# A change to a kernel

A Trainium2 kernel in raw Bass. Each change is traced through the code before it is run; then its result is given, and at the end why.

## The inputs

From the reference program:

~~~python
kernel_name = 'mk_flamingo_gated_d1_seqx_r4_4e5f4d'
~~~

The reference program's inputs, by name, type and shape:

~~~text
x: float32 [8, 256, 512]
ctx_2048: float32 [8, 256, 512]
mask_BxS2_bk0: bool [8, 256]
g_xattn: float32 [1]
g_ffn: float32 [1]
L0_ffn_w_router: float32 [8, 512]
L0_ffn_w_gate: float32 [8, 192, 512]
L0_ffn_w_up: float32 [8, 192, 512]
L0_ffn_w_down: float32 [8, 512, 192]
~~~

## The kernel

This version passes the check below. Parts that the changes do not touch are left out, as marked.

~~~python
import concourse.bass as bass
from concourse import mybir
from concourse.alu_op_type import AluOpType as ALU
from contextlib import ExitStack, nullcontext
B, S, D = 8, 256, 512
T = B * S
E, I = 8, 192
NTK = 16
NT = 39
NTP = 40
NF = 2 * T // 128
KC = 4
DW = 520
NB = 5
# ... lines 15 to 32 stand in the diff
    AX = mybir.AxisListType
    x2s = nc.dram_tensor("x2s", [ROWS, DW], fp32, kind="Internal").ap()
    ctx = ExitStack()
    with ctx:
        def sb(name, shape, dt=fp32, where=None):
            return (where or ctx).enter_context(nc.sbuf_tensor(name, shape, dt))
        def pb(name):
            return ctx.enter_context(nc.psum_tensor(name, [128, 512], fp32))
        def sem(name):
            return ctx.enter_context(nc.semaphore(name))
        WGh = sb("WGh", [128, E, KC, 2 * I], f32r)
        WGl = sb("WGl", [128, E, KC, 2 * I], f32r)
        WD1h = sb("WD1h", [128, E, D], f32r)
        WD1l = sb("WD1l", [128, E, D], f32r)
        WD2 = sb("WD2", [128, E, D], f32r)
        WGhf = WGh[:].rearrange("p e k c -> p (e k c)")
        WGlf = WGl[:].rearrange("p e k c -> p (e k c)")
        CS = sb("CS", [128, 525])
        ident = CS[:, 0:128]
        io128 = CS[:, 128:256]
# ... lines 53 to 60 left out
        io40 = CS[:, 342:382]
# ... lines 62 to 65 left out
        tri = CB[:, 0:128]
        onesb = CB[:, 128:256]
# ... lines 68 to 73 stand in the diff
        nb2 = sb("nb2", [128, 16])
        mv1 = sb("mv1", [128, 16, 2])
        mv2 = sb("mv2", [128, 16, 2])
        st = sb("st", [128, 2, 6])
        nmx = sb("nmx", [128, 16])
        rsum = sb("rsum", [128, 16])
        rinv = sb("rinv", [128, 16])
        GB = sb("GB", [128, 10])
# ... lines 82 to 85 left out
        IXI = sb("IXI", [128, NTP], i32)
        ER = sb("ER", [1, NTP], i32)
# ... lines 88 to 95 stand in the diff
        CX = sb("CX", [128, 2, 2, DW], where=a)
        XL = sb("XL", [128, D], where=a)
        XLT = sb("XLT", [128, 2, KC, 128], where=a)
        P = sb("P", [128, 2, S], where=a)
        PT = sb("PT", [128, 2, 2, 128], where=a)
# ... lines 101 to 109 stand in the diff
        mb = sb("mb", [128, S + E], bf16, where=a)
        gr = sb("gr", [B, 2], where=a)
        gt = sb("gt", [B, 2], where=a)
        va = sb("va", [B, 1], where=a)
        gv = sb("gv", [B, 10], where=a)
# ... lines 115 to 124 left out
        Qi = sb("Qi", [128, 2, 2], i32, where=a)
        rr = sb("rr", [128, 2, 2], where=a)
        nti = sb("nti", [128, E], i32, where=a)
        ntf = sb("ntf", [128, E], where=a)
# ... lines 129 to 136 left out
        zz = P[:, 0, 0:NTP]
# ... lines 138 to 140 left out
        XG = sb("XG", [128, NX, DW], where=b_)
# ... lines 142 to 150 left out
        YT = sb("YT", [128, NB, D], where=b_)
# ... lines 152 to 155 left out
        PC, PTB = pb("PC"), pb("PTB")
        SC = [S0, S1]
        HV = DW // 2
        V0 = 512 - HV
        CW = PC[:, 16:32]
# ... lines 161 to 165 left out
        s_x = [sem(f"s_xb{i}") for i in range(NXT)]
        s_ct = [sem(f"s_ct{i}") for i in range(2)]
        s_cx = [sem(f"s_cx{i}") for i in range(2)]
        s_ws = [sem(f"s_ws{i}") for i in range(NST)]
# ... lines 170 to 177 left out
        s_st1 = sem("s_st1")
# ... lines 179 to 184 left out
        s_sc = sem("s_sc")
        s_mx = sem("s_mx")
# ... lines 187 to 189 left out
        s_pv = sem("s_pv")
        s_x2 = sem("s_x2")
# ... lines 192 to 197 stand in the diff
        s_wrc = sem("s_wrc")
        s_cwp = sem("s_cwp")
        s_cw = sem("s_cw")
# ... lines 201 to 208 left out
        s_cb = sem("s_cb")
        s_oh = sem("s_oh")
# ... lines 211 to 216 stand in the diff
        s_cnt = sem("s_cnt")
        s_tsb = sem("s_tsb")
# ... lines 219 to 238 left out
        s_cj = sem("s_cj")
        s_y = sem("s_y")
# ... lines 241 to 247 stand in the diff
                c = slice(1536 * e + 512 * n, 1536 * e + 512 * n + 512)
                return wgu[3 * e + n], WGlf[:, c].bitcast(fp32), WGhf[:, c], WGlf[:, c]
            if n == 4:
# ... lines 251 to 261 stand in the diff
        def _(sp):
            def loadx(k):
                if k >= NXT:
                    sp.wait_ge(s_so[(k - NXT) % 4], 16 * ((k - NXT) // 4 + 1))
                    sp.wait_ge(s_y2, k - NXT + 1)
                sp.dma_start(X[:, k % NXT, :], x[k // 2][:, k % 2, :]).then_inc(s_x[k % NXT], 16)
            def loadct(b):
                if b >= 2:
                    sp.wait_ge(s_sc, 2 * (b - 1))
                sp.dma_start(CT[:, b % 2, :, 0:S], ctxt[b]).then_inc(s_ct[b % 2], 16)
            def loadcx(b):
                if b >= 2:
                    sp.wait_ge(s_pv, 2 * (b - 1))
                sp.dma_start(CX[:, b % 2, :, 0:D], ctxn[b]).then_inc(s_cx[b % 2], 16)
# ... lines 276 to 283 stand in the diff
            sp.dma_start(mrow[:], mask).then_inc(s_m, 16)
            sp.dma_start(gr[:, :], gates).then_inc(s_m, 16)
            sp.dma_start(CB[:, :], cstb).then_inc(s_cb2, 16)
            sp.dma_start(WR[:, :, :], wr).then_inc(s_cb2, 16)
# ... lines 288 to 294 left out
            for u in units(1):
                loadw(u)
            for k in range(4, NXT):
                loadx(k)
            sp.wait_ge(s_z, 1)
            for i in range(NB):
                r = slice(T + 128 * i, T + 128 * i + 128)
                sp.dma_start(x2s[r, :], Z).then_inc(s_zd, 16)
                sp.dma_start(out[r, :], Z[:, 0:D]).then_inc(s_zd, 16)
            for s in range(STEPS + 2):
                if s % 2 == 1 and 2 <= (s + 1) // 2 < B:
                    loadct((s + 1) // 2)
                if s % 2 == 0 and 2 <= s // 2 < B:
                    loadcx(s // 2)
                if NXT <= s + 3 < NTK:
# ... lines 310 to 318 stand in the diff
                    sp.dma_start(rows(x2s, k)[:, 0:D], Y2[:, k % 2, :]).then_inc(s_sy[k % 2], 16)
                k = s - 3
# ... lines 321 to 331 stand in the diff
            pool.wait_ge(s_c, 16)
            last = [None]
# ... lines 334 to 336 left out
            def rstd(mv, k, rs, s_in, s_out):
                last[0] = (s_out, k + 1)
                pool.wait_ge(s_in, k + 1)
                pool.tensor_tensor(out=rs[:, k:k + 1], in0=mv[:, k, 1:2], in1=mhalf, op=ALU.pow).then_inc(s_out, 1)
            def lo(u):
                pool.wait_ge(s_wh, u + 1)
                _, raw, hi, low = wunit(u)
                half = part(u)[1] == 4
                p = slice(64, 128) if half else slice(0, 128)
                if half:
                    settle()
                pool.tensor_tensor(out=low, in0=raw[p], in1=hi[p].bitcast(fp32), op=ALU.subtract).then_inc(s_wl, 1)
                last[0] = (s_wl, u + 1)
                if half:
                    settle()
# ... lines 352 to 364 stand in the diff
            pool.wait_ge(s_zd, 32 * NB)
            pool.wait_ge(s_sy[0], 16 * 8)
# ... lines 367 to 381 left out
            def fence(j):
                with pool.If((turns[(j - 1) // 13] & (1 << (j - 1) % 13)) != 0):
# ... lines 384 to 387 left out
            turns = [pool.value_load(TN[0:1, g:g + 1], min_val=0, max_val=(1 << 13) - 1) for g in range(3)]
            live = tiles_of(pool)
            for j in range(NT):
                with lives(pool, live, j):
# ... lines 392 to 394 left out
                    pool.indirect_dma_start(out=out, out_offset=bass.IndirectOffsetOnAxis(ap=IXI[:, j:j + 1], axis=0),
                                            in_=YT[:, j % NB, :], in_offset=None, compute_op=ALU.add)\
# ... lines 397 to 404 stand in the diff
                    pool.wait_ge(s_add[j % NB], 16 * (j // NB + 1))
            for j in range(NT - NX, NT):
                with lives(pool, live, j - NX):
                    pool.wait_ge(s_g[j % NX], 16 * (j // NX + 1))
        @block.scalar
        def _(act):
            act.wait_ge(s_m, 32)
            act.activation(gt[:, :], gr[:, :], ACT.Tanh).then_inc(s_gt, 1)
            def ev1(k):
# ... lines 414 to 416 left out
                act.activation(XLT[:, k % 2, :, :], A0[:, :].rearrange("p (k c) -> p k c", k=KC), ACT.Copy)\
                    .then_inc(s_xt, 1)
            def exp(k):
# ... lines 420 to 426 stand in the diff
                if k >= 2:
                    act.wait_ge(s_pv, k - 1)
                act.activation(PT[:, k % 2, :, :], A1[:, 0:256].rearrange("p (k c) -> p k c", k=2),
                               ACT.Copy).then_inc(s_pt, 1)
            def xln(k):
# ... lines 432 to 434 left out
                act.activation(XL[:, :], X[:, k % NXT, :], ACT.Identity, bias=nb1[:, k:k + 1],
                               scale=rs1[:, k:k + 1]).then_inc(s_xl, 1)
            def x2ln(k):
                act.wait_ge(s_nb2, k + 1)
                if k == 0:
                    act.wait_ge(s_zd, 32 * NB)
                if k >= 2:
                    act.wait_ge(s_sy[k % 2], 16 * (k // 2))
                act.activation(Y2[:, k % 2, :], X[:, k % NXT, :], ACT.Identity, bias=nb2[:, k:k + 1],
                               scale=rs2[:, k:k + 1]).then_inc(s_y2, 1)
            def hi(u):
                act.wait_ge(s_ws[u % NST], 16 * (u // NST + 1))
                act.activation(wunit(u)[2], wunit(u)[1], ACT.Copy).then_inc(s_wh, 1)
            xln(0)
            for s in range(STEPS):
                if s < NTK:
                    ev1(s)
                if s + 1 < NTK:
# ... lines 453 to 460 stand in the diff
                    act.activation(e2[:, :, :], dd[:, :, :], ACT.Exp).then_inc(s_e2, 1)
                if 0 <= s - 3 < NTK:
                    x2ln(s - 3)
                if 0 <= s - 1 < NTK:
                    exp(s - 1)
                for u in units(s):
                    hi(u)
# ... lines 468 to 470 left out
            act.activation(EJ[:, :, :], PL[:, 0:NTP * E].rearrange("p (j e) -> p j e", e=E), ACT.Copy,
                           scale=GB[:, 8:9])\
                .then_inc(s_ej, 1)
            def xhi(j):
# ... lines 475 to 477 left out
                act.activation(XTh[:, j % 2, :, :], (A0, A1)[j % 2][:, :].rearrange("p (k c) -> p k c", k=KC),
                               ACT.Copy).then_inc(s_xh, 1)
            def silu(j):
# ... lines 481 to 483 left out
                act.activation(SG[:, j % 2, :], SC[j % 2][:, 0:I], ACT.Silu).then_inc(s_sg, 1)
            def hhi(j):
# ... lines 486 to 488 left out
                act.activation(HTh[:, j % 2, :, :], (PC, PTB)[j % 2][:, 0:256].rearrange("p (k c) -> p k c", k=2),
                               ACT.Copy).then_inc(s_hh, 1)
            def yev(j):
                act.wait_ge(s_dn, j + 1)
                act.wait_ge(s_cj, j + 1)
                if j >= NB:
                    act.wait_ge(s_add[j % NB], 16 * (j // NB))
# ... lines 496 to 514 stand in the diff
        @block.vector
        def _(dve):
            chain = [0]
            def link(ins):
                chain[0] += 1
                ins.then_inc(s_d, 1)
                dve.wait_ge(s_d, chain[0])
# ... lines 522 to 524 left out
            link(dve.memset(gv[:, :], 0.0))
            def mark(ins):
                chain[0] += 1
                ins.then_inc(s_d, 1)
# ... lines 529 to 546 stand in the diff
                    .then_inc(s_out, 1)
# ... lines 548 to 560 stand in the diff
                if k == 0:
                    dve.wait_ge(s_gb, 1)
                    dve.tensor_copy(GB[:, :], A1[:, 0:10]).then_inc(s_gbc, 1)
# ... lines 564 to 569 stand in the diff
                done[k] = n
                yield
            def x2(k):
                need(done[k])
                dve.wait_ge(s_pv, k + 1)
                xt = X[:, k % NXT, :]
                dve.wait_ge(s_xw, k + 1)
                dve.scalar_tensor_tensor(out=LG[:, k, :], in0=PV[:, V0 + D:V0 + DW], scalar=rinv[:, k:k + 1],
                                         in1=XW[:, k, :], op0=ALU.mult, op1=ALU.add).then_inc(s_lg, 1)
                dve.scalar_tensor_tensor(out=xt, in0=PV[:, V0:V0 + D], scalar=rinv[:, k:k + 1], in1=xt,
# ... lines 580 to 586 stand in the diff
                    n = mark(dve.max(out=mx[:, i, :], in_=LG[:, 2 * b + i, :]))
                    yield
                need(n)
                for i in range(2):
                    last = dve.max_index(out=ix[:, i, :], in_max=mx[:, i, :], in_values=LG[:, 2 * b + i, :])
                    if i == 0:
                        yield
                last.then_inc(s_lc, 1)
                yield
            def gap(b):
                if b:
                    dve.wait_ge(s_e2, b)
                n = mark(dve.tensor_tensor(dd[:, :, :], mx[:, :, 1:2], mx[:, :, 0:1], ALU.subtract))
                yield
                need(n)
                dve.wait_ge(s_rs2, 2 * b + 2)
                dve.tensor_tensor(dd[:, :, :], dd[:, :, :], rs2[:, 2 * b:2 * b + 2].unsqueeze(2), ALU.mult)\
                    .then_inc(s_dd, 1)
                yield
            def ranks(b):
                dve.wait_ge(s_lc, b + 1)
                n = mark(dve.tensor_tensor(OH[:, :, :, :], io8,
                                           ix[:, :, 0:2].unsqueeze(3).to_broadcast([128, 2, 2, E]), ALU.is_equal))
                yield
                need(n)
                dve.tensor_tensor(MS[:, b, :, :], OH[:, :, 0, :], OH[:, :, 1, :], ALU.add).then_inc(s_ms, 1)
                yield
                if b >= RB:
                    return
                dve.wait_ge(s_ms, b + 1)
                dve.wait_ge(s_rn, b + 1)
                n = mark(dve.tensor_tensor(Rt[:, :], Rn[:, b, :], MS[:, b, 0, :], ALU.add))
                yield
                need(n)
                dve.tensor_tensor(Rn[:, b + 1, :], Rt[:, :], MS[:, b, 1, :], ALU.add).then_inc(s_rn, 1)
                yield
            def slots(b):
                dve.wait_ge(s_cum, b + 1)
                dve.tensor_tensor(pr[:, :, :, :], OH[:, :, :, :],
                                  PC[:, 0:16].rearrange("p (i e) -> p i e", i=2).unsqueeze(2)
                                  .to_broadcast([128, 2, 2, E]), ALU.mult).then_inc(s_cr, 1)
                yield
                dve.wait_ge(s_cr, b + 1)
                n = mark(dve.reduce_sum(sl[:, :, :], pr[:, :, :, :], AX.X))
                yield
                need(n)
                n = mark(dve.tensor_scalar(Qi[:, :, :], sl[:, :, :], 1.0 / 128, -0.49609375, ALU.mult, ALU.add))
                yield
                need(n)
                n = mark(dve.scalar_tensor_tensor(out=rr[:, :, :], in0=Qi[:, :, :], scalar=-128.0, in1=sl[:, :, :],
                                                  op0=ALU.mult, op1=ALU.add))
# ... lines 638 to 651 stand in the diff
                dve.wait_ge(s_e2, b + 1)
                n = mark(dve.tensor_scalar(den[:, :, :], e2[:, :, :], 1.0, None, ALU.add))
                yield
                need(n)
                n = mark(dve.reciprocal(cc[:, :, 0:1], den[:, :, :]))
                yield
                need(n)
                n = mark(dve.tensor_tensor(cc[:, :, 1:2], cc[:, :, 0:1], e2[:, :, :], ALU.mult))
                yield
                need(n)
                n = mark(dve.tensor_tensor(pc[:, :, :, :], OH[:, :, :, :],
                                           cc[:, :, :].unsqueeze(3).to_broadcast([128, 2, 2, E]), ALU.mult))
                yield
                need(n)
                dve.tensor_tensor(comb[:, 2 * b:2 * b + 2, :], pc[:, :, 0, :], pc[:, :, 1, :], ALU.add)\
                    .then_inc(s_cb, 1)
                yield
            def tiles():
                dve.wait_ge(s_cnt, 1)
                n = mark(dve.tensor_scalar(nti[:, :], CN, 1.0 / 128, 0.49609375, ALU.mult, ALU.add))
                yield
                need(n)
                n = mark(dve.tensor_copy(ntf[:, :], nti[:, :]))
                yield
                need(n)
                n = mark(dve.tensor_tensor(pn[:, :, :], lte, ntf[:, :].unsqueeze(1).to_broadcast([128, 2, E]),
                                           ALU.mult))
                yield
                need(n)
                n = mark(dve.reduce_sum(sv[:, :], pn[:, :, :], AX.X))
                yield
                need(n)
                n = mark(dve.tensor_scalar(bad[:, :], sv[:, 1:2], lq, 1000.0, ALU.is_le, ALU.mult))
                yield
                need(n)
                n = mark(dve.scalar_tensor_tensor(out=jq[:, :], in0=sv[:, 0:1], scalar=lq, in1=bad[:, :],
                                                  op0=ALU.add, op1=ALU.add))
                yield
                need(n)
                dve.tensor_scalar(sel[:, :], io40, jq[:, 0:1], None, ALU.is_equal).then_inc(s_sel, 1)
                yield
            def braid(p, q):
                for _ in p:
                    next(q, None)
                    yield
                yield from q
            def queue(*parts):
                for p in parts:
                    yield from p
            side = []
            def weave(main, every):
                def step():
                    while side:
                        if next(side[0], side) is not side:
                            return
                        side.pop(0)
                wait = 0
                for _ in main:
                    for _ in range(wait):
                        step()
                    wait = 2 if every else 1
                while every > 1 and side:
                    step()
# ... lines 715 to 720 stand in the diff
                pass
            link(dve.tensor_reduce(va[:, :], mrow[:, :], AX.X, ALU.max))
            dve.tensor_scalar(mb[0:B, 0:S], mbf, va[:, 0:1], None, ALU.mult).then_inc(s_mb, 1)
            dve.wait_ge(s_gt, 1)
            link(dve.tensor_scalar(gv[:, 0:8], ident[0:B, 0:B], va[:, 0:1], gt[:, 0:1], ALU.mult, ALU.mult))
            dve.tensor_scalar(gv[:, 8:9], ident[0:B, 0:1], gt[:, 1:2], None, ALU.mult).then_inc(s_gv, 1)
            dve.wait_ge(s_wm, 1)
            for i in range(2):
                dve.scalar_tensor_tensor(out=CT[:, i, :, S:S + E], in0=WM.unsqueeze(1).to_broadcast([128, KC, E]),
                                         scalar=-1.0 / D, in1=WR[:, :, :], op0=ALU.mult, op1=ALU.add)\
                    .then_inc(s_wrc, 1)
            for _ in queue(st1(1), nbias(mv1, rs1, nb1, 1, s_rs1, s_nb1)):
                pass
            def cwcopy(b):
                dve.wait_ge(s_cwp, b + 1)
                dve.tensor_copy(CX[:, b % 2, :, D:DW], CW.rearrange("p (i e) -> p i e", i=2))\
                    .then_inc(s_cw, 1)
                yield
            for s in range(STEPS):
                main = []
                if 0 <= s - 3 < NTK:
# ... lines 742 to 770 stand in the diff
            dve.wait_ge(s_tab, B)
            dve.tensor_copy(Tsb[:, :], PTB[:, 0:128]).then_inc(s_sel, 1)
            dve.wait_ge(s_ixp, 1)
            link(dve.scalar_tensor_tensor(out=zz, in0=PC[:, 0:NTP], scalar=0.0, in1=padr, op0=ALU.is_equal,
                                          op1=ALU.mult))
            dve.scalar_tensor_tensor(out=IXI[:, :], in0=PC[:, 0:NTP], scalar=float(T), in1=zz,
                                     op0=ALU.add, op1=ALU.add).then_inc(s_ixi, 1)
            dve.wait_ge(s_erp, 1)
            dve.tensor_copy(ER[:, :], PO[0:1, 0:NTP]).then_inc(s_er, 1)
            dve.wait_ge(s_er, 1)
            link(dve.tensor_tensor(TF[:, :], ER[:, 1:40], ER[:, 0:39], ALU.not_equal))
# ... lines 782 to 788 stand in the diff
                dve.wait_ge(s_xh, j + 1)
                dve.tensor_tensor(XTl[:, j % 2, :, :], (A0, A1)[j % 2][:, :].rearrange("p (k c) -> p k c", k=KC),
                                  XTh[:, j % 2, :, :].bitcast(fp32), ALU.subtract).then_inc(s_xlo, 1)
            def mul(j):
# ... lines 793 to 795 left out
                dve.tensor_tensor(H[:, j % 2, 0:I], SG[:, j % 2, :], SC[j % 2][:, I:2 * I], ALU.mult)
                dve.tensor_tensor(H[:, j % 2, I:256], SG[:, j % 2, 128:I], SC[j % 2][:, I + 128:2 * I], ALU.mult)\
                    .then_inc(s_h, 1)
            def hlo(j):
                dve.wait_ge(s_hh, j + 1)
                dve.tensor_tensor(HTl[:, j % 2, :, :],
                                  (PC, PTB)[j % 2][:, 0:256].rearrange("p (k c) -> p k c", k=2),
                                  HTh[:, j % 2, :, :].bitcast(fp32), ALU.subtract).then_inc(s_hl, 1)
            def coef(j):
                if j >= 4:
# ... lines 806 to 823 stand in the diff
                for _ in range(n):
                    pe.matmul(S0[:, 0:128], m, m, start=True, stop=True)
# ... lines 826 to 832 left out
            def tp(k):
# ... lines 834 to 838 left out
                for c in range(2):
                    m = pe.transpose(A1[:, 128 * c:128 * c + 128],
                                     P[:, k % 2, 128 * c:128 * c + 128], ident)
                m.then_inc(s_tp, 1)
            def score(k):
                b = k // 2
                pe.wait_ge(s_xt, k + 1)
                pe.wait_ge(s_ct[b % 2], 16 * (b // 2 + 1))
                if k >= 2:
                    pe.wait_ge(s_ex, k - 1)
                    pe.wait_ge(s_xw, k - 1)
                o = SC[k % 2][:, 0:S + E]
                pe.matmul(o, idb[:, b:b + 1].to_broadcast([128, 128]), mb[:, :], start=True, stop=False)
# ... lines 852 to 855 left out
            def pv(k):
                b = k // 2
                pe.wait_ge(s_pt, k + 1)
                pe.wait_ge(s_cx[b % 2], 16 * (b // 2 + 1))
                if k:
                    pe.wait_ge(s_x2, k)
                pe.wait_ge(s_cw, b + 1)
                for h in range(2):
                    for c in range(2):
                        m = pe.matmul(PV[:, V0 + HV * h:V0 + HV * h + HV], PT[:, k % 2, c, :],
                                      CX[:, b % 2, c, HV * h:HV * h + HV], start=(c == 0), stop=(c == 1))
                m.then_inc(s_pv, 1)
            def cxw(b):
                if b >= 3:
                    pe.wait_ge(s_cr, b - 2)
                for i in range(2):
                    for c in range(KC):
                        m = pe.matmul(CW[:, E * i:E * i + E], CT[:, b % 2, c, 128 * i:128 * i + 128],
                                      CT[:, b % 2, c, S:S + E], start=(c == 0), stop=(c == KC - 1))
                m.then_inc(s_cwp, 1)
            def cum(b):
# ... lines 877 to 879 left out
                pe.wait_ge(s_cw, min(b + 3, B))
# ... lines 881 to 891 left out
            def tab(b):
                for n in range(4):
                    pe.wait_ge(s_oh, 4 * b + n + 1)
                    m = pe.matmul(PTB[:, 0:128], TA[:, n, :], TB[:, n, :], start=(b == 0 and n == 0),
                                  stop=(b == B - 1 and n == 3))
# ... lines 897 to 900 left out
            for s in range(STEPS):
                if s < NTK:
                    t1(s)
                if s == 0:
                    pe.wait_ge(s_cb2, 32)
                    for c in range(KC):
                        m = pe.matmul(WM, ones64[:, 0:1].to_broadcast([128, 128]), WR[:, c, :], start=(c == 0),
# ... lines 908 to 910 left out
                if 0 <= s - 2 < NTK:
# ... lines 912 to 915 left out
                if 0 <= s - 1 < NTK:
                    score(s - 1)
                if s == 1:
                    pe.wait_ge(s_gv, 1)
# ... lines 920 to 929 stand in the diff
                if s >= 5 and s % 2 == 1 and (s - 5) // 2 < B:
                    cum((s - 5) // 2)
                if s == 2 * B + 3:
                    pe.wait_ge(s_x2, NTK)
                    for t in range(2 * RB, 2 * B):
                        pe.matmul(CN, onesb, MS[:, t // 2, t % 2, :], start=(t == 2 * RB), stop=False)
                    pe.matmul(CN, onesb, Rn[:, RB, :], start=False, stop=True).then_inc(s_cnt, 1)
                if s >= 6 and s % 2 == 0 and (s - 6) // 2 < B:
                    if s == 2 * B + 4:
                        pe.wait_ge(s_sel, 1)
# ... lines 940 to 952 stand in the diff
            def tx(j):
                pe.wait_ge(s_g[j % NX], 16 * (j // NX + 1))
# ... lines 955 to 960 left out
            def gu(j, e):
                if j >= 2:
                    pe.wait_ge(s_h, j - 1)
                o = SC[j % 2][:, 0:2 * I]
# ... lines 965 to 993 left out
                    .then_inc(s_dn, 1)
            tx(0)
# ... lines 996 to 1003 stand in the diff
                    if 0 <= j - AHEAD < NT - NF:
                        own[NF + j - AHEAD] = expert(NF + j - AHEAD)
                    if j == AHEAD + NT - NF:
                        live = tiles_of(pe)
# ... lines 1008 to 1012 left out
            for j in range(NF, NT + 1):
                with pe.If(live == j):
# ... lines 1015 to 1035 left out
def kernel(**inputs):
    import numpy as np
    import concourse.bacc as bacc
    from concourse.bass_utils import run_bass_kernel_spmd
    g = {k: np.asarray(v) for k, v in inputs.items()}
    x = np.ascontiguousarray(g["x"].reshape(B, 128, 2, D))
    ctx = g["ctx_2048"].reshape(B, 128, 2, D)
    ctxn = np.ascontiguousarray(ctx)
    ctxt = np.ascontiguousarray(ctx.reshape(B, 128, 2, KC, 128).transpose(0, 4, 3, 2, 1).reshape(B, 128, KC, S))
# ... lines 1045 to 1066 left out
    for name, v in arrays.items():
        feed[f"in_{name}"] = v
        args.append(nc.dram_tensor(f"in_{name}", v.shape, mybir.dt.from_np(v.dtype), kind="ExternalInput").ap())
    args.append(nc.dram_tensor("out_0", (ROWS, D), mybir.dt.float32, kind="ExternalOutput").ap())
# ... lines 1071 to 1073 left out
~~~

## The check

Each version is built for the chip and then run in the instruction-level simulator with its race detector on. The run must end, and the outputs must be finite and agree with the reference within bounds. A version can fail by a data race, a semaphore race, a deadlock, NaN or inf, wrong values, a read of memory that it has not written, or a refusal by the build. The simulator fills memory that was never written with NaN and refuses most reads of bytes that still belong to an earlier tile. The race detector takes semaphore waits and drains, with what follows from them, as order. Queue order serves between TensorE's matmuls and transposes, except in the row-tile case below; on another engine it does not order a compute instruction's write after an earlier compute instruction's read, whatever the distance. It also counts as data races, when nothing orders them, two engines on one PSUM bank and 32-partition quadrant, reads included; two matmuls from different row tiles of one tiling mode into one bank and quadrant; and two Pool instructions in which different Q7 cores both read or both write the same 16 partitions, the cores being counted from each operand's start partition. A wait on an engine's compute instruction covers its earlier compute instructions. Most reads of SBUF or PSUM bytes last written under another tensor's name are refused, padding included.

## Change 1, to the kernel above

~~~diff
--- before.py
+++ after.py
@@ -15,18 +15,16 @@
 ROWS = T + 128 * NB
 NU = 5 * E
 NST = 8
-SPLIT = [0, 1, 1] + [2] * 15 + [1] * 4
-NUA = NU - 4
-HOLD = [3, 5, 7, 9]
+PRE = 15
 NXT = 7
 EPS = 1e-5
 RB = 6
 AHEAD = 12
-SCALE = float(D) ** -0.5
 def flamingo(nc, x, ctxn, ctxt, mask, gates, wr, wgu, wd1, wd2, cst, cstb, out):
     fp32 = mybir.dt.float32
     f32r = mybir.dt.float32r
     bf16 = mybir.dt.bfloat16
+    f16 = mybir.dt.float16
     i32 = mybir.dt.int32
     u32 = mybir.dt.uint32
     ACT = mybir.ActivationFunctionType
@@ -68,6 +66,7 @@
         idb = CB[:, 256:264]
         ebr = CB[:, 264:272]
         WR = sb("WR", [128, KC, E])
+        WS = sb("WS", [128, 2, 512])
         rs1 = sb("rs1", [128, 16])
         rs2 = sb("rs2", [128, 16])
         nb1 = sb("nb1", [128, 16])
@@ -88,8 +87,9 @@
         TF = sb("TF", [1, 39])
         TW = sb("TW", [1, 39])
         TN = sb("TN", [1, 3], i32)
-        LN = sb("LN", [1, 1], i32)
-        lnf = sb("lnf", [1, 1])
+        LN = sb("LN", [1, 2], i32)
+        lnf = sb("lnf", [1, 2])
+        lat = sb("lat", [1, 5])
         a = ExitStack()
         X = sb("X", [128, NXT, D], where=a)
         CT = sb("CT", [128, 2, KC, S + E], where=a)
@@ -101,9 +101,9 @@
         Y2 = sb("Y2", [128, 2, D], where=a)
         XW = sb("XW", [128, NTK, E], where=a)
         LG = sb("LG", [128, NTK, E], where=a)
-        WS = sb("WS", [128, 2, 512], where=a)
-        TA = sb("TA", [128, 4, 128], f32r, where=a)
-        TB = sb("TB", [128, 4, 128], f32r, where=a)
+        TA = sb("TA", [128, 4, 128], f16, where=a)
+        TB = sb("TB", [128, 4, 128], f16, where=a)
+        ioh = sb("ioh", [128, 128], f16, where=a)
         Z = Y2[:].rearrange("p i d -> p (i d)")[:, 0:DW]
         mrow = sb("mrow", [B, S], mybir.dt.uint8, where=a)
         mbf = P[0:B, 0, :]
@@ -192,6 +192,8 @@
         s_st2 = sem("s_st2")
         s_rs2 = sem("s_rs2")
         s_y2 = sem("s_y2")
+        s_ioh = sem("s_ioh")
+        s_sw = sem("s_sw")
         s_wm = sem("s_wm")
         s_xw = sem("s_xw")
         s_lg = sem("s_lg")
@@ -211,6 +213,7 @@
         s_tab = sem("s_tab")
         s_wh = sem("s_wh")
         s_wl = sem("s_wl")
+        s_wd = sem("s_wd")
         s_so = [sem(f"s_so{i}") for i in range(4)]
         s_sy = [sem(f"s_sy{i}") for i in range(2)]
         s_scb = sem("s_scb")
@@ -241,7 +244,7 @@
         s_add = [sem(f"s_add{i}") for i in range(NB)]
         block = ctx.enter_context(nc.Block())
         def part(u):
-            return u // 5, (u % 5 if u < NU - 5 else (u - 1) % 5)
+            return u // 5, u % 5
         def wunit(u):
             e, n = part(u)
             if n < 3:
@@ -251,11 +254,17 @@
                 return wd2[e], WS[:, e % 2, :], WD2[:, e, :], WD2[64:128, e, :]
             return wd1[e], WD1l[:, e, :].bitcast(fp32), WD1h[:, e, :], WD1l[:, e, :]
         def units(s):
-            return range(*[min(NUA, sum(SPLIT[:max(0, n)])) for n in (s, s + 1)])
-        STEPS = NTK + 9
+            return [s - 1] if 1 <= s <= PRE else []
+        def due(e):
+            return 6 + 5 * (e - PRE // 5)
+        def split(u):
+            return (s_wl, u + 1) if u < PRE else (s_wd, u - PRE + 1)
+        STEPS = NTK + 5
         def tiles_of(eng):
             eng.wait_ge(s_ln, 1)
             return eng.value_load(LN[0:1, 0:1], min_val=NF, max_val=NT)
+        def crowded(eng):
+            return eng.value_load(LN[0:1, 1:2], min_val=0, max_val=1)
         def lives(eng, n, j):
             return eng.If(n > j) if j >= NF else nullcontext()
         @block.sync
@@ -276,8 +285,10 @@
             def rows(to, k):
                 return to[k // 2 * S:(k // 2 + 1) * S, :].rearrange("(p i) d -> p i d", i=2)[:, k % 2, :]
             def loadw(u):
+                if u >= NST:
+                    sp.wait_ge(s_wh, u - NST + 1)
                 if part(u)[1] == 4 and u >= 10:
-                    sp.wait_ge(s_wl, 5 * part(u)[0] - 5)
+                    sp.wait_ge(*split(u - 10))
                 sp.dma_start(wunit(u)[1], wunit(u)[0]).then_inc(s_ws[u % NST], 16)
             loadx(0)
             sp.dma_start(CS[:, :], cst).then_inc(s_c, 16)
@@ -310,9 +321,8 @@
                     loadx(s + 3)
                 for u in units(s + 2):
                     loadw(u)
-                if s == NTK + 3:
-                    for u in range(NUA, NU):
-                        loadw(u)
+                if NTK + 1 <= s < NTK + 7:
+                    loadw(PRE + s - NTK - 1)
                 k = s - 4
                 if 0 <= k < NTK:
                     sp.wait_ge(s_y2, k + 1)
@@ -321,11 +331,13 @@
                 if 0 <= k < NTK:
                     sp.wait_ge(s_x2, k + 1)
                     sp.dma_start(rows(out, k), X[:, k % NXT, :]).then_inc(s_so[k % 4], 16)
-                if s >= 8 and s % 2 == 0 and (s - 8) // 2 < B:
-                    b = (s - 8) // 2
+                if s >= 6 and s % 2 == 0 and (s - 6) // 2 < B:
+                    b = (s - 6) // 2
                     sp.wait_ge(s_cb, b + 1)
                     sp.dma_start(x2s[b * S:(b + 1) * S, D:DW].rearrange("(p i) d -> p i d", i=2),
                                  comb[:, 2 * b:2 * b + 2, :]).then_inc(s_scb, 16)
+            for u in range(PRE + 6, NU):
+                loadw(u)
         @block.gpsimd
         def _(pool):
             pool.memset(Z, 0.0).then_inc(s_z, 1)
@@ -352,13 +364,10 @@
             rstd(mv1, 0, rs1, s_st1, s_rs1)
             rstd(mv1, 1, rs1, s_st1, s_rs1)
             for s in range(STEPS):
-                if s != NTK + 2:
-                    for u in units(s - 1)[0:1]:
-                        lo(u)
+                for u in units(s - 1):
+                    lo(u)
                 if 0 <= s - 3 < NTK:
                     rstd(mv2, s - 3, rs2, s_st2, s_rs2)
-                for u in units(s - 1)[0 if s == NTK + 2 else 1:]:
-                    lo(u)
                 if s + 2 < NTK:
                     rstd(mv1, s + 2, rs1, s_st1, s_rs1)
             pool.wait_ge(s_ixi, 1)
@@ -397,8 +406,6 @@
                         .then_inc(s_add[j % NB], 16)
                     if j + NX < NT:
                         gather(j + NX)
-                    if j in HOLD:
-                        lo(NUA + HOLD.index(j))
             landed(NF)
             for j in range(NF, NT):
                 with lives(pool, live, j):
@@ -420,7 +427,7 @@
                 act.wait_ge(s_mx, k + 1)
                 if k >= 2:
                     act.wait_ge(s_tp, k - 1)
-                act.activation(P[:, k % 2, :], SC[k % 2][:, 0:S], ACT.Exp, bias=nmx[:, k:k + 1], scale=SCALE,
+                act.activation(P[:, k % 2, :], SC[k % 2][:, 0:S], ACT.Exp, bias=nmx[:, k:k + 1], scale=1.0,
                                accum_out=rsum[:, k:k + 1]).then_inc(s_ex, 1)
             def evp(k):
                 act.wait_ge(s_tp, k + 1)
@@ -453,8 +460,8 @@
                     xln(s + 1)
                 if 0 <= s - 2 < NTK:
                     evp(s - 2)
-                if s == 2 * B + 3 or s >= 6 and s % 2 == 0 and (s - 6) // 2 < B - 1:
-                    b = (s - 5) // 2
+                if s == 2 * B + 2 or s >= 5 and s % 2 == 1 and (s - 5) // 2 < B - 1:
+                    b = (s - 4) // 2
                     act.wait_ge(s_dd, b + 1)
                     if b:
                         act.wait_ge(s_cb, b)
@@ -496,19 +503,21 @@
                 act.activation(YT[:, j % NB, :], (PO, PL)[j % 2][:, :], ACT.Copy, scale=cj[:, j % 4:j % 4 + 1])\
                     .then_inc(s_y, 1)
             xhi(0)
-            live = None
+            live, crowd = tiles_of(act), crowded(act)
+            with act.If(crowd != 0):
+                for u in range(PRE, NU):
+                    hi(u)
             for j in range(NT):
                 with lives(act, live, j):
                     silu(j)
-                    if j == AHEAD:
-                        live = tiles_of(act)
                     if j + 1 < NT:
                         xhi(j + 1)
                     if j >= 1:
                         yev(j - 1)
                     hhi(j)
-                    if j + 1 in HOLD:
-                        hi(NUA + HOLD.index(j + 1))
+                    if PRE + j < NU:
+                        with act.If(crowd == 0):
+                            hi(PRE + j)
             for j in range(NF, NT + 1):
                 with act.If(live == j):
                     yev(j - 1)
@@ -529,18 +538,18 @@
                 return chain[0]
             def need(n):
                 dve.wait_ge(s_d, n)
-            def stats(src, mv, k, s_out):
+            def stats(src, mv, k, s_out, by):
                 n = mark(dve.bn_stats(st[:, k % 2, :], src))
                 yield
                 need(n)
                 n = mark(dve.bn_aggr(mv[:, k, :], st[:, k % 2, :]))
                 yield
                 need(n)
-                dve.tensor_scalar(mv[:, k, 1:2], mv[:, k, 1:2], EPS, None, ALU.add).then_inc(s_out, 1)
+                dve.tensor_scalar(mv[:, k, 1:2], mv[:, k, 1:2], EPS, by, ALU.add, ALU.mult).then_inc(s_out, 1)
                 yield
             def st1(k):
                 dve.wait_ge(s_x[k % NXT], 16 * (k // NXT + 1))
-                yield from stats(X[:, k % NXT, :], mv1, k, s_st1)
+                yield from stats(X[:, k % NXT, :], mv1, k, s_st1, float(D))
             def nbias(mv, rs, nb, k, s_in, s_out):
                 dve.wait_ge(s_in, k + 1)
                 dve.tensor_scalar(nb[:, k:k + 1], mv[:, k, 0:1], rs[:, k:k + 1], -1.0, ALU.mult, ALU.mult)\
@@ -548,13 +557,7 @@
                 yield
             def rowmax(k):
                 dve.wait_ge(s_sc, k + 1)
-                n = mark(dve.reduce_max(nmx[:, k:k + 1], SC[k % 2][:, 0:S], AX.X))
-                yield
-                dve.tensor_scalar(XW[:, k, :], SC[k % 2][:, S:S + E], mv1[:, k, 1:2], rs1[:, k:k + 1],
-                                  ALU.mult, ALU.mult).then_inc(s_xw, 1)
-                yield
-                need(n)
-                dve.tensor_scalar(nmx[:, k:k + 1], nmx[:, k:k + 1], -SCALE, None, ALU.mult).then_inc(s_mx, 1)
+                dve.reduce_max(nmx[:, k:k + 1], SC[k % 2][:, 0:S], AX.X, negate=True).then_inc(s_mx, 1)
                 yield
             done = {}
             def norm(k):
@@ -564,6 +567,9 @@
                     dve.wait_ge(s_gbc, 1)
                 dve.wait_ge(s_ex, k + 1)
                 n = mark(dve.reciprocal(rinv[:, k:k + 1], rsum[:, k:k + 1]))
+                yield
+                dve.tensor_scalar(XW[:, k, :], SC[k % 2][:, S:S + E], mv1[:, k, 1:2], rs1[:, k:k + 1],
+                                  ALU.mult, ALU.mult).then_inc(s_xw, 1)
                 yield
                 need(n)
                 n = mark(dve.tensor_tensor(rinv[:, k:k + 1], rinv[:, k:k + 1], GB[:, k // 2:k // 2 + 1], ALU.mult))
@@ -580,7 +586,7 @@
                                          op0=ALU.mult, op1=ALU.add).then_inc(s_x2, 1)
                 yield
                 dve.wait_ge(s_x2, k + 1)
-                yield from stats(xt, mv2, k, s_st2)
+                yield from stats(xt, mv2, k, s_st2, 1.0)
             def top2(b):
                 dve.wait_ge(s_lg, 2 * b + 2)
                 for i in range(2):
@@ -638,14 +644,16 @@
                 yield
                 if b:
                     dve.wait_ge(s_tab, b)
-                dve.tensor_tensor(TA[:, :, :], io128.unsqueeze(1).to_broadcast([128, 4, 128]),
+                else:
+                    dve.wait_ge(s_ioh, 1)
+                dve.tensor_tensor(TA[:, :, :], ioh[:, :].unsqueeze(1).to_broadcast([128, 4, 128]),
                                   Qi[:, :, :].rearrange("p i k -> p (i k)").unsqueeze(2).to_broadcast([128, 4, 128]),
                                   ALU.is_equal)
                 yield
                 need(n)
                 for i in range(2):
                     for k in range(2):
-                        dve.tensor_scalar(TB[:, 2 * i + k, :], io128, rr[:, i, k:k + 1],
+                        dve.tensor_scalar(TB[:, 2 * i + k, :], ioh[:, :], rr[:, i, k:k + 1],
                                           tv[:, 2 * b + i:2 * b + i + 1], ALU.is_equal, ALU.mult).then_inc(s_oh, 1)
                         yield
             def coefs(b):
@@ -715,6 +723,7 @@
             for _ in st1(0):
                 pass
             dve.wait_ge(s_c, 16)
+            dve.tensor_copy(ioh[:, :], io128).then_inc(s_ioh, 1)
             dve.wait_ge(s_m, 32)
             link(dve.tensor_scalar(mbf, mrow[:, :], 1e30, -1e30, ALU.mult, ALU.add))
             for _ in nbias(mv1, rs1, nb1, 0, s_rs1, s_nb1):
@@ -742,29 +751,23 @@
                     main.append(x2(s - 3))
                 if s + 2 < NTK:
                     main.append(st1(s + 2))
+                if s % 2 == 1 and s // 2 < B:
+                    main.append(cwcopy(s // 2))
                 if 0 <= s - 3 < NTK:
                     main.append(nbias(mv2, rs2, nb2, s - 3, s_rs2, s_nb2))
                 if 0 <= s - 1 < NTK:
                     main.append(rowmax(s - 1))
                 if s + 2 < NTK:
                     main.append(nbias(mv1, rs1, nb1, s + 2, s_rs1, s_nb1))
-                if s % 2 == 1 and s // 2 < B:
-                    main.append(cwcopy(s // 2))
                 if 0 <= s - 1 < NTK:
                     main.append(norm(s - 1))
-                if s >= 5 and s % 2 == 1 and (s - 5) // 2 < B:
-                    side.append(top2((s - 5) // 2))
-                    side.append(ranks((s - 5) // 2))
-                    side.append(gap((s - 5) // 2))
-                    if (s - 5) // 2 == B - 1:
-                        side.append(coefs(B - 1))
-                if s >= 6 and s % 2 == 0 and (s - 6) // 2 < B:
-                    side.append(slots((s - 6) // 2))
-                    if (s - 6) // 2 < B - 1:
-                        side.append(coefs((s - 6) // 2))
-                if s == 2 * B + 4:
-                    side[:] = [braid(queue(*side), tiles())]
-                weave(queue(*main), (s >= NTK) + (s >= NTK + 3))
+                if s >= 4 and s % 2 == 0 and (s - 4) // 2 < B:
+                    side += [top2((s - 4) // 2), ranks((s - 4) // 2), gap((s - 4) // 2)]
+                if s >= 5 and s % 2 == 1 and (s - 5) // 2 < B - 1:
+                    side += [coefs((s - 5) // 2), slots((s - 5) // 2)]
+                if s == 2 * B + 2:
+                    side.append(braid(slots(B - 1), queue(coefs(B - 1), tiles())))
+                weave(queue(*main), (s >= NTK) + (s >= NTK + 2))
             dve.wait_ge(s_sel, 1)
             dve.tensor_tensor(selE[:, :, :], sel[:, :].unsqueeze(2).to_broadcast([128, NTP, E]),
                               eq8.unsqueeze(1).to_broadcast([128, NTP, E]), ALU.mult).then_inc(s_sel, 1)
@@ -782,7 +785,9 @@
             link(dve.tensor_tensor(TW[:, :], TF[:, :], bit[0:1, :], ALU.mult))
             link(dve.reduce_sum(TF[:, 0:3], TW[:, :].rearrange("p (g b) -> p g b", g=3), AX.X))
             dve.tensor_copy(TN[:, :], TF[:, 0:3]).then_inc(s_tn, 1)
-            link(dve.reduce_sum(lnf[:, :], ntf[0:1, :], AX.X))
+            dve.reduce_sum(lnf[:, 0:1], ntf[0:1, :], AX.X)
+            link(dve.tensor_tensor(lat[:, :], ER[:, due(PRE // 5) - 1:due(E - 1):5], io40[0:1, PRE // 5:E], ALU.is_ge))
+            link(dve.reduce_max(lnf[:, 1:2], lat[:, :], AX.X))
             dve.tensor_copy(LN[:, :], lnf[:, :]).then_inc(s_ln, 1)
             dve.wait_ge(s_ej, 1)
             def xlo(j):
@@ -806,18 +811,27 @@
                     dve.wait_ge(s_y, j - 3)
                 link(dve.tensor_tensor(cj8[:, j % 2, :], XG[:, j % NX, D:DW], EJ[:, j, :], ALU.mult))
                 dve.reduce_sum(cj[:, j % 4:j % 4 + 1], cj8[:, j % 2, :], AX.X).then_inc(s_cj, 1)
+            def lo(u):
+                dve.wait_ge(s_wh, u + 1)
+                _, raw, hi, low = wunit(u)
+                p = slice(64, 128) if part(u)[1] == 4 else slice(0, 128)
+                dve.tensor_tensor(low, raw[p], hi[p].bitcast(fp32), ALU.subtract).then_inc(s_wd, 1)
             xlo(0)
-            live = None
+            live, crowd = tiles_of(dve), crowded(dve)
+            with dve.If(crowd != 0):
+                for u in range(PRE, NU):
+                    lo(u)
             for j in range(NT):
                 with lives(dve, live, j):
                     mul(j)
-                    if j == AHEAD:
-                        live = tiles_of(dve)
                     if j + 1 < NT:
                         xlo(j + 1)
                     dve.wait_ge(s_g[j % NX], 16 * (j // NX + 1))
                     coef(j)
                     hlo(j)
+                    if PRE + j < NU:
+                        with dve.If(crowd == 0):
+                            lo(PRE + j)
         @block.tensor
         def _(pe):
             def warm(n, m=CB[:, 0:128]):
@@ -920,10 +934,7 @@
                     for h in range(2):
                         m = pe.matmul(A1[64 * h:64 * h + 64, 0:10], ones64[0:B, :], gv[:, :], start=True, stop=True)
                     m.then_inc(s_gb, 1)
-                if s % 2 == 1 and s // 2 < B:
-                    cxw(s // 2)
-                if 0 <= s - 2 < NTK:
-                    pv(s - 2)
+                    cxw(0)
                 if s == NTK + 2:
                     pe.wait_ge(s_pt, NTK)
                     warm(15)
@@ -940,13 +951,17 @@
                         pe.wait_ge(s_x2, NTK)
                         pe.matmul(PO[0:1, 0:NTP], eq, sel[:, :], start=True, stop=True).then_inc(s_erp, 1)
                     tab((s - 6) // 2)
+                if 0 <= s - 2 < NTK:
+                    pv(s - 2)
+                if s >= 2 and s % 2 == 0 and s // 2 < B:
+                    cxw(s // 2)
             pe.wait_ge(s_sel, 3)
             pe.matmul(PC[:, 0:NTP], Tsb[:, :], sel[:, :], start=True, stop=True).then_inc(s_ixp, 1)
             pe.matmul(PL[:, 0:NTP * E], onesb, selE[:, :, :].rearrange("p j e -> p (j e)"), start=True, stop=True)\
                 .then_inc(s_ejp, 1)
             warm(32)
             pe.wait_ge(s_er, 1)
-            pe.wait_ge(s_wl, NUA)
+            pe.wait_ge(s_wl, PRE)
             pe.wait_ge(s_ixi, 1)
             def expert(j):
                 return pe.value_load(ER[0:1, j:j + 1], min_val=0, max_val=E - 1)
@@ -996,8 +1011,8 @@
             own, live = {0: expert(0)}, None
             for j in range(NT):
                 with lives(pe, live, j):
-                    if j == NTK:
-                        pe.wait_ge(s_wl, NU)
+                    if j in [due(e) for e in range(PRE // 5, E)]:
+                        pe.wait_ge(s_wd, j - 1)
                     gu(j, own[j])
                     if j + 1 < NF:
                         own[j + 1] = expert(j + 1)
~~~

### Trace

1. Hunks, in the diff's order.
 - Constants: PRE=15 replaces SPLIT, NUA, HOLD and SCALE; f16 is added.
 - `WS` leaves stack `a`. `LN` and `lnf` become [1,2], `lat` [1,5] is new, `TA`/`TB` become f16, and `ioh` is new.
 - Semaphores: `s_ioh`, `s_sw`, `s_wd`.
 - `part`, `units`, `due`, `split`, STEPS=21, `crowded`.
 - sync: `loadw` waits on `s_wh` and `split`; late loads move; the comb store moves two steps earlier.
 - gpsimd: `lo` only for u<15.
 - scalar: exp scale 1.0; e2 one step earlier; `hi` under `crowd`.
 - vector: `stats` gains a factor; XW moves to `norm`; negated row max; f16 one-hots; new side schedule; `lat`; `lo`.
 - tensor: `cxw` and `pv` change places; waits on `s_wd`.

2. Scaling. mv1 holds D(var+eps), so rs1 is rstd/sqrt(D) and the scores come out already scaled. XW multiplies by mv1·rs1, and rs1²·D(var+eps)=1, so XW is unchanged. `negate=True` gives -max, as the exp bias needs at scale 1.0. Values agree.

3. Does the later XW read lose its PSUM bank to the next score? `score(k)` carries `pe.wait_ge(s_xw, k - 1)` and `s_ex`, so XW(k-2) is done before SC[k%2] is rewritten. In `norm`, XW follows `dve.wait_ge(s_ex, k + 1)`, so ACT is off the bank. `warm(15)` at s=18 writes S0 after `s_pt` 16. That lies behind exp(15), hence `s_mx` 16, which DVE issues after XW(14). Closed.

4. f16 one-hots. TA is 0/1. IXI is PC plus 2048, with zero tested as padding, so the tv values appear to be t-2048. Integers up to 2048 in magnitude are exact in f16. The contents of `tv` are left out. `ioh` has its writer `tensor_copy(ioh, io128)` and `dve.wait_ge(s_ioh, 1)` in slots(0). No fault shown.

5. Weights. `loadw(u)` for u≥8 waits `s_wh` u-7, so each `s_ws` slot has one DMA in flight. u=14 waits `s_wl` 5, u=24 waits `s_wl` 15, u=29 waits `s_wd` 5, and u=39 waits `s_wd` 15 and `s_wh` 32. SP issues 0..14 by s=13, 15..20 at s=17..22, and 21..39 after the loop. In the uncrowded case DVE finishes unit 15+j in trip j. PE at j=6 waits 5, at 16 waits 15, at 26 waits 25. Each wait is met at least one trip earlier. `ER[:, 5:26:5]` has five elements, matching `lat` and `io40[0:1, 3:8]`. In the crowded case ACT and DVE take 15..39 in the same order as SP loads them. No cycle.

6. WS is now outside `a`, so it survives into the second phase. `a` loses 4096 for WS and 2048 from TA/TB, and gains 256, while the permanent part gains 4096 for WS. The b stack is partly left out, so no total is formed.

7. Side queue. Main yields per full step are x2 4, st1 3, nbias 1, rowmax 1, nbias 1, norm 3, which is 13, plus 1 for cwcopy on odd s. That leaves 12 and 13 side steps. Side work is 4+4+2=10 on even s and 5+9=14 on odd s, so in the full steps one step spills over and is absorbed. At s=18 the queue drains. slots(7) needs cum(7) at PE s=19, and tiles needs `s_cnt`, also at s=19. PE needs no later DVE step for either in the printed waits. coefs(7) needs e2 at ACT s=18, fed by gap(7), which is queued before the braid. No deadlock shown.

8. `pv` and `cxw`. Before, at odd s=2b+1 PE ran `score(2b)` and then `cxw(b)`. After, cxw(0) follows score(0) at s=1, and for b≥1 the line is `if s >= 2 and s % 2 == 0 and s // 2 < B: cxw(s // 2)`, so cxw(b) runs at s=2b.
 Is PC safe? cxw(b) waits `s_cr` b-2, and slots(b-3) reaches its first yield as the sixth side step of DVE step 2b-1. `cum(b)` waits `s_cw` b+3, and cxw(b+2) was issued at s=2b+4. Closed.

9. Is CT[b%2] loaded when cxw(b) reads it? The reads are `CT[:, b % 2, c, 128 * i:128 * i + 128]`, written by `sp.dma_start(CT[:, b % 2, :, 0:S], ctxt[b]).then_inc(s_ct[b % 2], 16)`. The body of `cxw` is printed whole, and its only wait is `s_cr` for b≥3. The printed wait on `s_ct` is in `score`: `pe.wait_ge(s_ct[b % 2], 16 * (b // 2 + 1))` with b=k//2. score(2b) runs at PE step s=2b+1, one step after cxw(b).

10. First trip, s=2: PE issues score(1), which waits `s_ct[0]` ≥ 16, then pv(0), which waits `s_cx[0]`, then cxw(1), which reads CT[:,1]. The first wait on `s_ct[1]` ≥ 16 comes in score(2) at s=3. Middle trip, s=6, cxw(3): CT[:,1] is being refilled by loadct(3), issued by SP at its s=5 after `s_sc` ≥ 4. PE last waited `s_ct[1]` for batch 1 (16), and the needed 32 is waited in score(6) at s=7. Last trip, s=14, cxw(7): the wait for 64 is in score(14) at s=15.

11. Could another path order the load? Loads of X, CX and CT signal separate semaphores. The Trainium skill's DMA page says nothing orders DMAs across the 16 engines, and that only the full completion count means the data has landed, so a wait on a sibling load proves nothing. pv waits `s_cx`, a different load. cwcopy(b) waits `s_cwp`, which cxw itself raises. t1 and the lines around tp are partly left out; in the passing code score already ran before cxw and supplied this wait, so nothing printed calls for a second one there. The suspicion stands.

12. Is the reverse direction safe? loadct(b) waits `s_sc` 2(b-1), and score(2b-3) at s=2b-2 follows cxw(b-2) at s=2b-4. So overwriting after the read is ordered; only the write-then-read side is missing.

13. The fault is the CT read in cxw(b), b=1..7, against the DMA that fills it. The missing order does not depend on timing, because the detector counts semaphore order, and the first case is at s=2. Stale or unwritten context would be a consequence only if the load is late. The weight, scale and side-queue changes hold as printed. The forecast is a data race on CT between the SP load and the PE matmul.

Verdict before the run: it fails with a data race (chance of passing: 6 in 100).

### Result

The version failed with a data race.

~~~text
RaceCondition: Single-core race (core 0)
READ(CT) without proper synchronization with prior op WRITE(CT) that updates s_ct0 to 32, but this READ only waited on s_ct0 >= 16. The prior op is SDMA packets on HWDGE queue of SP (qSPDynamicHW) engines 0,1,2,3,4,5,6,7,8,9,10,11,12,13,14,15 (#30 on engine 0).
Prior Instruction I-84 :  SP DMACopy wait:S[s_sc]>=2 out=[dt.float32@CT_set:[[2112, 128], [264, 4], [1, 256]]] in=[dt.float32@in_ctxt_set+262144:[[256, 512], [1, 1], [1, 256]]] queue=qSPDynamicHW mode=Copy oob_is_err=True cce_op=AluOpType.bypass single_packet=False ant_dge_precooked=False  update:S[s_ct0]+=16
Current Instruction I-4136 :  PE Matmult out=[dt.float32@PC_set+16:[[512, 128], [1, 8]]] in=[dt.float32@CT_set+256:[[2112, 128], [1, 8]], dt.float32@CT_set:[[2112, 128], [1, 128]]] start_tensor_calc=True stop_tensor_calc=False tile_size=(128, 128) tile_position=(0, 0) 
~~~

## Trying a fix

Steps 9 and 10 of the trace found this fault. The load with `s_sc>=2` is `loadct(2)`, which takes `s_ct0` to 32; the `PC+16` matmul is `cxw(2)`, covered only to 16. Trace step 10 put the first case at `cxw(1)`, which the message does not name. `cxw` must wait for its own batch.

~~~diff
--- before.py
+++ after.py
@@ -881,4 +881,5 @@
                 m.then_inc(s_pv, 1)
             def cxw(b):
+                pe.wait_ge(s_ct[b % 2], 16 * (b // 2 + 1))
                 if b >= 3:
                     pe.wait_ge(s_cr, b - 2)
~~~

Every `cxw(b)` now waits for the full count of its own load, 32 for batch 2. `loadct(b)` needs only `s_sc` 2(b-1), met by scores before PE step 2b, so no cycle shows. The next increment of the same semaphore follows `score(2b+1)`, hence this wait. What remains is what the early stop hid: the later side queue, the late weights under `crowd`, and left-out lines with the stack totals. Chance of passing: 79 in 100.

The patched version deadlocked.

~~~text
DeadlockException: Deadlock detected!
simulate(): machine quiescent with 17 timeline(s) still parked — deadlock:
  core 0 I-109: parked on SemWait { wait: SyncWait { sync_type: semaphore, id: 142, ant_name: Some("s_pv"), wait_mode: sem_ge_imm, wait_value: Some(4), wait_reg: None }, receive_overhead_ns: 0 }
  core 0 I-1339: parked on SemWait { wait: SyncWait { sync_type: semaphore, id: 134, ant_name: Some("s_nb2"), wait_mode: sem_ge_imm, wait_value: Some(3), wait_reg: None }, receive_overhead_ns: 4 }
  core 0 I-2548: parked on SemWait { wait: SyncWait { sync_type: semaphore, id: 161, ant_name: Some("s_cum"), wait_mode: sem_ge_imm, wait_value: Some(1), wait_reg: None }, receive_overhead_ns: 7 }
  core 0 I-2550: parked on DeviceAcquire { device: Engine { engine: DVE, component: WAIT_STAGE }, role: OTHER, parts: DeviceParts { mask: 65535, mode: 0 } }
[cut]
~~~

### A second try, on top of the first

The race is gone; a deadlock that its stop at `cxw(2)` hid now shows. DVE is parked in `slots(0)` on `s_cum` 1. The PE line is cut, but `cum(0)` waits `s_cw` 3, which `cwcopy(2)` raises in DVE step 5. There `x2` and `st1` yield 4+3 times before `cwcopy`. `weave` runs a side step after each yield but the first: five for `coefs(0)`, and the sixth enters `slots(0)` first. PE stays before `pv(3)`, hence `s_pv` 4 missing on SP; `nbias` comes later, hence `s_nb2` 3. Queueing `slots` at odd steps set it off. A repair can put `cwcopy(b+2)` before `slots(b)`. First in `main` it precedes every side step, whatever spills over, and the early `slots` and the `s_cw` guard on `PC` stay.

~~~diff
--- before.py
+++ after.py
@@ -748,10 +748,10 @@
             for s in range(STEPS):
                 main = []
+                if s % 2 == 1 and s // 2 < B:
+                    main.append(cwcopy(s // 2))
                 if 0 <= s - 3 < NTK:
                     main.append(x2(s - 3))
                 if s + 2 < NTK:
                     main.append(st1(s + 2))
-                if s % 2 == 1 and s // 2 < B:
-                    main.append(cwcopy(s // 2))
                 if 0 <= s - 3 < NTK:
                     main.append(nbias(mv2, rs2, nb2, s - 3, s_rs2, s_nb2))
~~~

`cwcopy(b)` now opens DVE step 2b+1. It needs `cxw(b)`, which PE issues right after `pv(2b-2)`, awaited by `x2(2b-2)` anyway. Its further waits are the CT load and `s_cr` b-2, raised by `slots(b-3)` in step 2b-1, so no cycle shows. The total of yields is unchanged. The drain at step 18, the crowded branch and left-out lines have still not run past this point. Chance of passing: 77 in 100.

The patched version passed the check.

The race went with the first try and the deadlock with the second; the patched version was not run on a chip. Both waits are cured: `cxw` takes its own load's count, and the copy precedes `slots` in DVE's queue. The move gives up running `x2` and `st1` ahead of `cwcopy(b)`. The second try's "right after `pv(2b-2)`" holds for b≥1 only: `cxw(0)` follows `score(0)` in PE step 1, and `cwcopy(0)` opens DVE step 1. Queueing `slots` after `cwcopy` would be another place to mend. The late weights' crowded branch was not tested alone.

## Why change 1 failed

The deciding rule for the race stands on the Trainium skill's DMA page: data has landed only at the full completion count. Before the change `score(2b)` ran earlier in the same PE step as `cxw(b)`, and its wait on the batch's count protected the read. A chip would be harmed too if the load is late, because the matmul would take batch 0's context or a mixture (not run).

The second fault rests on queue order: an engine parked on a wait issues nothing behind it. If that later instruction is what the awaited one needs, directly or through other engines, the wait can never be met. The Trainium skill's page on hangs lists such an unsatisfiable set of waits first. Before the change `slots(b)` was queued at even steps, one step after `cwcopy(b+2)`, so the copy stood ahead of it.

The trace in hindsight. Step 9 decided the race. Step 13 is false in "the first case is at s=2": the reported pair is `cxw(2)` at s=4. Step 11 is false in "a wait on a sibling load proves nothing": by the DMA page a semaphore increment lands after every earlier write of its engine, so on one queue, as here SP's, the full count of a later 16-engine load covers an earlier 16-engine one. That likely shields `cxw(1)`, whose load is queued early; the issue lines are left out. The result settles that no such load covers batch 2.

The deadlock was missed. Step 7's yield counts hold, but it asked only how many side steps fit and checked waits at the drain, so "No deadlock shown" is false. Step 8 placed `slots` as the sixth side step and named `cum`'s wait on `s_cw`, yet checked only when `cxw(b+2)` was issued, not when DVE reaches `cwcopy(b+2)`. Step 13's "side-queue changes hold as printed" falls with it. Steps 4 and 6 leaned partly on left-out lines. Step 12's "cxw(b-2) at s=2b-4" is off for b=2, because `cxw(0)` runs at s=1; that is still before `score(1)` at s=2, so its conclusion holds.

To carry over. When a matmul group is moved ahead of another on TensorE, list the semaphore waits that the other group performed for it, and check each buffer's first later refill, where the count must rise, not only the first load. When generators are interleaved into one engine's queue, write out the first busy step in issue order: a wait must not stand ahead of an instruction on which its own fulfilment depends.
